# Same-engine ordering on the shared scratch buffer across weight preparation, hidden products and outputs, plus two marker semaphores on the Pool and Vector queues

A Trainium2 kernel in raw Bass, reviewed for correctness before it was run.

## The reference

~~~python
import numpy as np
import jax
import jax.numpy as jnp
def _softmax(x, axis=-1):
    return jax.nn.softmax(x, axis=axis)
def _gelu(x):
    return jax.nn.gelu(x, approximate=True)
def _silu(x):
    return jax.nn.silu(x)
def _sigmoid(x):
    return jax.nn.sigmoid(x)
def _layernorm(x, axis=-1, eps=1e-05):
    m = jnp.mean(x, axis=axis, keepdims=True)
    v = jnp.var(x, axis=axis, keepdims=True)
    return (x - m) / jnp.sqrt(v + eps)
def _scatter_add(tgt, idx, src, axis=0):
    return tgt.at[idx].add(src)
def _segment_sum(src, seg, n):
    return jax.ops.segment_sum(src, seg, n)
kernel_name = 'mk_recurrent_d1_jaxref_r4_6749d9'
def setup_inputs(seed: int=0):
    np.random.seed(seed)
    _w = jnp.asarray
    def _L0_attn_setup():
        import jax, jax.numpy as jnp
        import numpy as np
        D_MODEL = 512
        N_HEADS = 16
        HEAD_DIM = D_MODEL // N_HEADS
        SCALE = HEAD_DIM ** (-0.5)
        key = jax.random.key(seed)
        ks = jax.random.split(key, 9)
        B, L, D = (4, 1024, D_MODEL)
        s = 1.0 / np.sqrt(D)
        inp = {'x': jax.random.normal(ks[0], (B, L, D), dtype=jnp.float32)}
        inp['Wq'] = jax.random.normal(ks[1], (D, D), dtype=jnp.float32) * s
        inp['bq'] = jnp.zeros((D,), dtype=jnp.float32)
        inp['Wk'] = jax.random.normal(ks[2], (D, D), dtype=jnp.float32) * s
        inp['bk'] = jnp.zeros((D,), dtype=jnp.float32)
        inp['Wv'] = jax.random.normal(ks[3], (D, D), dtype=jnp.float32) * s
        inp['bv'] = jnp.zeros((D,), dtype=jnp.float32)
        inp['Wo'] = jax.random.normal(ks[4], (D, D), dtype=jnp.float32) * s
        inp['bo'] = jnp.zeros((D,), dtype=jnp.float32)
        return inp
    _L0_attn_in = _L0_attn_setup()
    def _L0_ffn_setup():
        import jax, jax.numpy as jnp
        import numpy as np
        HIDDEN = 512
        INTER = 2048
        SCALE = 64.0
        def fwht(x):
            orig_shape = x.shape
            n = orig_shape[-1]
            x = x.reshape(-1, n)
            h = 1
            while h < n:
                x = x.reshape(-1, n // (2 * h), 2, h)
                a, b = (x[:, :, 0, :], x[:, :, 1, :])
                x = jnp.stack([a + b, a - b], axis=2).reshape(-1, n)
                h *= 2
            return (x / jnp.sqrt(jnp.asarray(n, x.dtype))).reshape(orig_shape)
        key = jax.random.key(seed)
        ks = jax.random.split(key, 8)
        inp = jax.random.normal(ks[0], (4, 512, HIDDEN), dtype=jnp.float32)
        SU_ug = jnp.where(jax.random.bernoulli(ks[1], 0.5, (HIDDEN,)), 1.0, -1.0).astype(jnp.float32)
        SU_dp = jnp.where(jax.random.bernoulli(ks[2], 0.5, (INTER,)), 1.0, -1.0).astype(jnp.float32)
        Wscale_ug = jax.random.uniform(ks[3], (2 * INTER,), jnp.float32, 0.5, 1.5)
        Wscale_dp = jax.random.uniform(ks[4], (HIDDEN,), jnp.float32, 0.5, 1.5)
        W_up = jax.random.normal(ks[5], (INTER, HIDDEN), dtype=jnp.float32) * 0.02
        W_gate = jax.random.normal(ks[6], (INTER, HIDDEN), dtype=jnp.float32) * 0.02
        W_down = jax.random.normal(ks[7], (HIDDEN, INTER), dtype=jnp.float32) * 0.02
        return {'input': inp, 'SU_ug': SU_ug, 'SU_dp': SU_dp, 'Wscale_ug': Wscale_ug, 'Wscale_dp': Wscale_dp, 'W_up': W_up, 'W_gate': W_gate, 'W_down': W_down}
    _L0_ffn_in = _L0_ffn_setup()
    _d = {'L0_attn_x': _L0_attn_in['x'], 'L0_attn_Wq': _L0_attn_in['Wq'], 'L0_attn_bq': _L0_attn_in['bq'], 'L0_attn_Wk': _L0_attn_in['Wk'], 'L0_attn_bk': _L0_attn_in['bk'], 'L0_attn_Wv': _L0_attn_in['Wv'], 'L0_attn_bv': _L0_attn_in['bv'], 'L0_attn_Wo': _L0_attn_in['Wo'], 'L0_attn_bo': _L0_attn_in['bo'], 'L0_ffn_SU_ug': _L0_ffn_in['SU_ug'], 'L0_ffn_SU_dp': _L0_ffn_in['SU_dp'], 'L0_ffn_Wscale_ug': _L0_ffn_in['Wscale_ug'], 'L0_ffn_Wscale_dp': _L0_ffn_in['Wscale_dp'], 'L0_ffn_W_up': _L0_ffn_in['W_up'], 'L0_ffn_W_gate': _L0_ffn_in['W_gate'], 'L0_ffn_W_down': _L0_ffn_in['W_down']}
    _x0 = _d['L0_attn_x']
    _d['L0_attn_x'] = jax.random.normal(jax.random.fold_in(jax.random.key(seed), 1), (8, 512, 512), dtype=_x0.dtype)
    del _x0
    return _d
def reference(L0_attn_x, L0_attn_Wq, L0_attn_bq, L0_attn_Wk, L0_attn_bk, L0_attn_Wv, L0_attn_bv, L0_attn_Wo, L0_attn_bo, L0_ffn_SU_ug, L0_ffn_SU_dp, L0_ffn_Wscale_ug, L0_ffn_Wscale_dp, L0_ffn_W_up, L0_ffn_W_gate, L0_ffn_W_down):
    def _L0_attn_ref(x, Wq, bq, Wk, bk, Wv, bv, Wo, bo):
        import jax, jax.numpy as jnp
        import numpy as np
        D_MODEL = 512
        N_HEADS = 16
        HEAD_DIM = D_MODEL // N_HEADS
        SCALE = HEAD_DIM ** (-0.5)
        B, L, D = x.shape
        H, Hd = (N_HEADS, HEAD_DIM)
        q = jnp.einsum('bld,ed->ble', x, Wq) + bq
        k = jnp.einsum('bld,ed->ble', x, Wk) + bk
        v = jnp.einsum('bld,ed->ble', x, Wv) + bv
        phi_q = jax.nn.elu(q) + 1.0
        phi_k = jax.nn.elu(k) + 1.0
        phi_q = phi_q.reshape(B, L, H, Hd)
        phi_k = phi_k.reshape(B, L, H, Hd)
        v = v.reshape(B, L, H, Hd)
        kv_sum = jnp.cumsum(phi_k * v, axis=1)
        context = (phi_q * kv_sum).reshape(B, L, D) * SCALE
        return jnp.einsum('bld,ed->ble', context, Wo) + bo
    def _L0_ffn_ref(input, SU_ug, SU_dp, Wscale_ug, Wscale_dp, W_up, W_gate, W_down):
        import jax, jax.numpy as jnp
        import numpy as np
        HIDDEN = 512
        INTER = 2048
        SCALE = 64.0
        def fwht(x):
            orig_shape = x.shape
            n = orig_shape[-1]
            x = x.reshape(-1, n)
            h = 1
            while h < n:
                x = x.reshape(-1, n // (2 * h), 2, h)
                a, b = (x[:, :, 0, :], x[:, :, 1, :])
                x = jnp.stack([a + b, a - b], axis=2).reshape(-1, n)
                h *= 2
            return (x / jnp.sqrt(jnp.asarray(n, x.dtype))).reshape(orig_shape)
        n = SU_ug.shape[0]
        x = input.reshape(-1, n)
        x = fwht(x * SU_ug) / SCALE
        x_up = x @ W_up.T * (Wscale_ug[:INTER] * SCALE)
        x_gate = x @ W_gate.T * (Wscale_ug[INTER:] * SCALE)
        x = jax.nn.silu(x_gate) * x_up
        x = fwht(x * SU_dp) / SCALE
        x = x @ W_down.T * (Wscale_dp * SCALE)
        return x.reshape(input.shape)
    x = L0_attn_x
    xn = _layernorm(x, axis=-1)
    s = _L0_attn_ref(xn, L0_attn_Wq, L0_attn_bq, L0_attn_Wk, L0_attn_bk, L0_attn_Wv, L0_attn_bv, L0_attn_Wo, L0_attn_bo)
    g = _silu(_L0_ffn_ref(xn, L0_ffn_SU_ug, L0_ffn_SU_dp, L0_ffn_Wscale_ug, L0_ffn_Wscale_dp, L0_ffn_W_up, L0_ffn_W_gate, L0_ffn_W_down))
    x = x + s * g
    return x
_drawn_inputs = setup_inputs
def setup_inputs(seed=0):
    import zlib
    import numpy as np
    out = dict(_drawn_inputs(seed))
    spreads = {'L0_attn_bq': (0.0, 0.305),
     'L0_attn_bk': (0.0, 0.281),
     'L0_attn_bv': (0.0, 0.1),
     'L0_attn_bo': (0.0, 0.8)}
    factors = {}
    for name, (base, spread) in spreads.items():
        noise = np.random.default_rng([zlib.crc32(name.encode()), seed]).standard_normal(out[name].shape)
        drawn = base * np.exp(spread * noise) if base else spread * noise
        out[name] = jnp.asarray(drawn.astype(out[name].dtype))
    for name, factor in factors.items():
        out[name] = (out[name] * factor).astype(out[name].dtype)
    return out
~~~

## The kernel before

This version failed with a data race:

~~~text
RaceCondition: Single-core race (core 0)
WRITE(scratch) without proper synchronization with prior op READ(scratch) which is DVE instruction #84, but this WRITE is only synchronized with DVE instructions through #82.
Prior Instruction I-857 : DVE TensorTensor out=[dt.float32@w_ug_set+1024:[[16384, 128], [1, 1024]]] in=[dt.float32@scratch_set:[[4096, 128], [1, 1024]], dt.float32@scratch_set+1024:[[4096, 128], [1, 1024]]] op=AluOpType.subtract  update:S[flown]++1
Current Instruction I-858 : DVE TensorTensor out=[dt.float32@scratch_set:[[4096, 128], [1024, 2], [1, 512]]] in=[dt.float32@w_ug_set+8192:[[16384, 128], [1024, 2], [1, 512]], dt.float32@w_ug_set+8704:[[16384, 128], [1024, 2], [1, 512]]] op=AluOpType.add 
~~~

~~~python
from contextlib import ExitStack
import concourse.bass as bass
from concourse import mybir
F32 = mybir.dt.float32
F16 = mybir.dt.float16
I32 = mybir.dt.int32
ALU = mybir.AluOpType
ACT = mybir.ActivationFunctionType
AX_X = mybir.AxisListType.X
REDUCE_MAX = bass.bass_isa.ReduceOp.max
P = 128
CHUNKS, T, D = 8, 512, 512
F = 2048
HEAD_DIM = D // 16
KB = D // P
TB = T // P
NI = F // P
BLOCKS = F // 512
EPS = 1e-5
X_SCALE = 1024.0
TOP = 14
TINY = 27
EXPONENT = 0x7F800000
BK, BV, BQ, SU_UG, SU_DP, WS_GATE, WS_UP = 0, 4, 8, 12, 16, 32, 48
VECS = 64
K, V, Q, O = range(4)
M_SU_UG, M_SU_DP, M_WS_DP, M_UG, M_DOWN, M_COEF = 4, 5, 6, 7, 7 + 2 * BLOCKS, 8 + 2 * BLOCKS
MAXIMA = M_COEF + 1
GATE, UP = 0, 1
HI, LO = 0, 1
def build(nc, x, wk_t, wv_t, wq_t, wo_t, gate_t, up_t, down_t, vecs, rows, ident_in, hada_in, out):
    with ExitStack() as ctx:
        def sb(name, shape, dt=F32):
            return ctx.enter_context(nc.sbuf_tensor(name, shape, dt))
        def sem(name):
            return ctx.enter_context(nc.semaphore(name))
        w_attn = sb("w_attn", [P, 4, 2, KB, D], F16)
        w_ug = sb("w_ug", [P, 2 * BLOCKS * KB * 512])
        w_down = sb("w_down", [P, NI * D])
        ug_raw = w_ug[:, :].rearrange("p (m b k n) -> p m b k n", m=2, b=BLOCKS, k=KB)
        ug = w_ug[:, :].bitcast(F16).rearrange("p (m b k s n) -> p m b k s n", m=2, b=BLOCKS, k=KB, s=2)
        down_raw = w_down[:, :].rearrange("p (k n) -> p k n", k=NI)
        down = w_down[:, :].bitcast(F16).rearrange("p (k s n) -> p k s n", k=NI, s=2)
        x_ln = sb("x_ln", [P, TB, D])
        x_res = sb("x_res", [P, TB, D])
        xt = sb("xt", [P, 2, KB, T], F16)
        e_k, r_k = sb("e_k", [P, T]), sb("r_k", [P, T])
        e_q, r_q = sb("e_q", [P, T]), sb("r_q", [P, T])
        v_sb = sb("v_sb", [P, T])
        ctx_f = sb("ctx_f", [P, KB, T])
        ctx_s = sb("ctx_s", [P, 2, KB, T], F16)
        scratch = sb("scratch", [P, 4096])
        silu = scratch[:, 0:1024].rearrange("p (r n) -> p r n", r=2)
        gate_g = scratch[:, 1024:2048].rearrange("p (r n) -> p r n", r=2)
        h_s = scratch[:, 2048:3072].bitcast(F16).rearrange("p (r s n) -> p r s n", r=2, s=2)
        h_f = scratch[:, 3072:3584]
        s_f = scratch[:, 3584:4096]
        fly = scratch[:, 0:2048]
        raw_o = scratch[:, 2048:4096].rearrange("p (k n) -> p k n", k=KB)
        raw_attn = [ctx_f[:, :, :],
                    ctx_s[:, :, :, :].rearrange("p s k n -> p (s k n)").bitcast(F32)
                    .rearrange("p (k n) -> p k n", k=KB),
                    x_res[:, :, :], raw_o]
        vec = sb("vec", [P, VECS])
        row = sb("row", [P, 2, D])
        bo_row, ws_dp_row = row[:, 0, :], row[:, 1, :]
        ident = sb("ident", [P, P])
        hada = sb("hada", [P, P])
        amax = sb("amax", [P, MAXIMA])
        amax_all = sb("amax_all", [P, MAXIMA])
        pw = sb("pw", [P, NI])
        s_attn, i_attn = sb("s_attn", [P, 4]), sb("i_attn", [P, 4])
        s_ug, i_ug = sb("s_ug", [P, 2 * BLOCKS]), sb("i_ug", [P, 2 * BLOCKS])
        coef_ug = sb("coef_ug", [P, 2 * BLOCKS, KB])
        bound = sb("bound", [P, NI])
        s_h, i_h = sb("s_h", [P, NI]), sb("i_h", [P, NI])
        gate_out = sb("gate_out", [P, NI])
        up_out = sb("up_out", [P, NI])
        coef_down = sb("coef_down", [P, NI])
        s_d, i_d = sb("s_d", [P, 1]), sb("i_d", [P, 1])
        su2 = sb("su2", [P, 1])
        stats = sb("stats", [P, TB, 6])
        mean_var = sb("mean_var", [P, TB, 2])
        var_eps, rstd = sb("var_eps", [P, TB]), sb("rstd", [P, TB])
        minus_half = sb("minus_half", [P, TB])
        ctx_max, ctx_max_all = sb("ctx_max", [P, KB + 1]), sb("ctx_max_all", [P, 1])
        s_c, i_c, o_out = sb("s_c", [P, 1]), sb("i_c", [P, 1]), sb("o_out", [P, 1])
        ring = [ctx.enter_context(nc.psum_tensor(f"ring{i}", [P, 512], F32)) for i in range(4)]
        down_ps = [ctx.enter_context(nc.psum_tensor(f"down{i}", [P, 512], F32)) for i in range(TB)]
        consts_loaded = sem("consts_loaded")
        attn_raw_loaded = [sem(f"attn_raw_loaded{m}") for m in range(4)]
        ug_raw_loaded = [sem(f"ug_raw_loaded{b}") for b in range(BLOCKS)]
        down_raw_loaded = sem("down_raw_loaded")
        x_ln_loaded, x_res_loaded, out_stored = sem("x_ln_loaded"), sem("x_res_loaded"), sem("out_stored")
        prep_step = sem("prep_step")
        dve_step = sem("dve_step")
        half_set = sem("half_set")
        max_ready, max_all_ready = sem("max_ready"), sem("max_all_ready")
        attn_hi, attn_split = sem("attn_hi"), sem("attn_split")
        flown = sem("flown")
        hada_done, ffn_hi, ffn_split = sem("hada_done"), sem("ffn_hi"), sem("ffn_split")
        coef_ready = sem("coef_ready")
        var_ready, rstd_ready = sem("var_ready"), sem("rstd_ready")
        xn_ready, xp_done, xt_hi, xt_ready = sem("xn_ready"), sem("xp_done"), sem("xt_hi"), sem("xt_ready")
        qkv_done = sem("qkv_done")
        k_evicted, v_evicted, q_evicted = sem("k_evicted"), sem("v_evicted"), sem("q_evicted")
        v_used, ctx_made = sem("v_used"), sem("ctx_made")
        ctx_max_ready, ctx_max_all_ready, ctx_split = sem("ctx_max_ready"), sem("ctx_max_all_ready"), sem("ctx_split")
        gate_done, up_done = sem("gate_done"), sem("up_done")
        silu_ready, up_read, h_ready, down_step = sem("silu_ready"), sem("up_read"), sem("h_ready"), sem("down_step")
        gate_ready = sem("gate_ready")
        o_done, o_read, out_ready = sem("o_done"), sem("o_read"), sem("out_ready")
        block = ctx.enter_context(nc.Block())
        def tokens(i):
            return x[i, :, :].rearrange("(t p) d -> p t d", p=P)
        @block.sync
        def _(sp):
            def load_x_ln(c):
                sp.dma_start(x_ln[:, :, :], tokens(c)).then_inc(x_ln_loaded, 16)
            def load_x_res(c):
                sp.dma_start(x_res[:, :, :], tokens(c)).then_inc(x_res_loaded, 16)
            def store(c):
                for t in range(TB):
                    sp.wait_ge(out_ready, 4 * c + t + 1)
                    sp.dma_start(out[c, t * P:(t + 1) * P, :], x_res[:, t, :]).then_inc(out_stored, 16)
                sp.wait_ge(out_stored, 64 * c + 64)
            load_x_ln(0)
            sp.dma_start(vec[:, :], vecs).then_inc(consts_loaded, 16)
            sp.dma_start(ident[:, :], ident_in).then_inc(consts_loaded, 16)
            for m, w in ((K, wk_t), (V, wv_t), (Q, wq_t)):
                sp.dma_start(raw_attn[m], w.rearrange("(k p) n -> p k n", p=P)).then_inc(attn_raw_loaded[m], 16)
            sp.dma_start(hada[:, :], hada_in).then_inc(consts_loaded, 16)
            sp.dma_start(row[:, :, :], rows.partition_broadcast(P)).then_inc(consts_loaded, 16)
            sp.dma_start(raw_attn[O], wo_t.rearrange("(k p) n -> p k n", p=P)).then_inc(attn_raw_loaded[O], 16)
            for b in range(BLOCKS):
                for m, w in ((GATE, gate_t), (UP, up_t)):
                    sp.dma_start(ug_raw[:, m, b, :, :],
                                 w[:, b * 512:(b + 1) * 512].rearrange("(k p) n -> p k n", p=P)) \
                        .then_inc(ug_raw_loaded[b], 16)
            sp.dma_start(down_raw, down_t.rearrange("(k p) n -> p k n", p=P)).then_inc(down_raw_loaded, 16)
            sp.wait_ge(attn_split, 12)
            load_x_res(0)
            sp.wait_ge(xp_done, 4)
            load_x_ln(1)
            with sp.Fori(0, CHUNKS - 2) as c:
                sp.wait_ge(xp_done, 4 * c + 8)
                load_x_ln(c + 2)
                store(c)
                load_x_res(c + 1)
            store(CHUNKS - 2)
            load_x_res(CHUNKS - 1)
            store(CHUNKS - 1)
        @block.gpsimd
        def _(pool):
            pool.memset(minus_half[:, :], -0.5).then_inc(half_set, 1)
            pool.wait_ge(half_set, 1)
            def rstd_of(n):
                pool.wait_ge(var_ready, n + 1)
                pool.tensor_tensor(rstd[:, :], var_eps[:, :], minus_half[:, :], ALU.pow).then_inc(rstd_ready, 1)
            def ctx_max_of(c):
                pool.wait_ge(ctx_max_ready, c + 1)
                pool.partition_all_reduce(ctx_max_all[:, :], ctx_max[:, KB:KB + 1], P, REDUCE_MAX) \
                    .then_inc(ctx_max_all_ready, 1)
            def weight_max(n, a, b):
                pool.wait_ge(max_ready, n + 1)
                pool.partition_all_reduce(amax_all[:, a:b], amax[:, a:b], P, REDUCE_MAX) \
                    .then_inc(max_all_ready, 1)
            rstd_of(0)
            weight_max(0, K, O)
            weight_max(1, O, M_UG)
            ctx_max_of(0)
            for b in range(BLOCKS):
                weight_max(2 + b, M_UG + 2 * b, M_UG + 2 * b + 2)
            weight_max(2 + BLOCKS, M_DOWN, MAXIMA)
            rstd_of(1)
            with pool.Fori(1, CHUNKS - 1) as c:
                ctx_max_of(c)
                rstd_of(c + 1)
            ctx_max_of(CHUNKS - 1)
        @block.scalar
        def _(act):
            def split_attn(m):
                for k in range(KB):
                    act.activation(w_attn[:, m, HI, k, :], raw_attn[m][:, k, :], ACT.Copy,
                                   scale=s_attn[:, m:m + 1]).then_inc(attn_hi, 1)
            def xt_high(c):
                for k in range(KB):
                    act.wait_ge(xp_done, 4 * c + k + 1)
                    act.activation(xt[:, HI, k, :], ring[k][:, :], ACT.Copy).then_inc(xt_hi, 1)
            def evict_qkv(c):
                for f in range(KB):
                    for j, m in enumerate((K, V, Q)):
                        n = 3 * f + j
                        bank = ring[n % 4]
                        act.wait_ge(qkv_done, 12 * c + n + 1)
                        unscale = i_attn[:, m:m + 1]
                        if m == V:
                            if not (isinstance(c, int) and c == 0 and f == 0):
                                act.wait_ge(v_used, 4 * c + f)
                            act.activation(v_sb[:, :], bank[:, :], ACT.Identity,
                                           bias=vec[:, BV + f:BV + f + 1], scale=unscale).then_inc(v_evicted, 1)
                            continue
                        e, r, b, done = (e_k, r_k, BK, k_evicted) if m == K else (e_q, r_q, BQ, q_evicted)
                        if not (isinstance(c, int) and c == 0 and f == 0):
                            act.wait_ge(ctx_made, 4 * c + f)
                        act.activation(e[:, :], bank[:, :], ACT.Exp, bias=vec[:, b + f:b + f + 1], scale=unscale)
                        act.activation(r[:, :], bank[:, :], ACT.Relu, bias=vec[:, b + f:b + f + 1],
                                       scale=unscale).then_inc(done, 1)
            def silu_gates(c):
                for i in range(NI):
                    act.wait_ge(gate_done, 16 * c + i + 1)
                    if not (isinstance(c, int) and c == 0 and i < 2):
                        act.wait_ge(up_read, 16 * c + i - 1)
                    act.activation(silu[:, i % 2, :], ring[(12 + 2 * i) % 4][:, :], ACT.Silu,
                                   scale=gate_out[:, i:i + 1]).then_inc(silu_ready, 1)
            def silu_outs(c):
                act.wait_ge(down_step, 16 * c + 16)
                for t in range(TB):
                    if not (isinstance(c, int) and c == 0 and t < 2):
                        act.wait_ge(out_ready, 4 * c + t - 1)
                    act.activation(gate_g[:, t % 2, :], down_ps[t][:, :], ACT.Silu,
                                   scale=i_d[:, 0:1]).then_inc(gate_ready, 1)
            for n, m in enumerate((K, V, Q)):
                act.wait_ge(coef_ready, 1)
                split_attn(m)
            xt_high(0)
            evict_qkv(0)
            act.wait_ge(coef_ready, 2)
            split_attn(O)
            n = 0
            for b in range(BLOCKS):
                act.wait_ge(coef_ready, 3 + b)
                for m in (GATE, UP):
                    for k in range(KB):
                        act.wait_ge(hada_done, n + 1)
                        act.activation(ug[:, m, b, k, HI, :], down_ps[n % 4][:, :], ACT.Copy,
                                       scale=coef_ug[:, 2 * b + m, k:k + 1]).then_inc(ffn_hi, 1)
                        n += 1
            act.wait_ge(coef_ready, 3 + BLOCKS)
            silu_gates(0)
            xt_high(1)
            silu_outs(0)
            with act.Fori(1, CHUNKS - 1) as c:
                evict_qkv(c)
                silu_gates(c)
                xt_high(c + 1)
                silu_outs(c)
            evict_qkv(CHUNKS - 1)
            silu_gates(CHUNKS - 1)
            silu_outs(CHUNKS - 1)
        @block.vector
        def _(dve):
            class Chain:
                def __init__(self, counter, base):
                    self.counter, self.base, self.n = counter, base, 0
                def after(self, ins):
                    self.n += 1
                    ins.then_inc(self.counter, 1)
                    dve.wait_ge(self.counter, self.base + self.n)
            prep = Chain(prep_step, 0)
            def pow2(chain, src, factor, scale, inverse):
                t = pw[:, 0:src.free_size()]
                chain.after(dve.tensor_scalar(t, src, factor, None, ALU.mult))
                chain.after(dve.tensor_scalar(t.bitcast(I32), t.bitcast(I32), EXPONENT, None, ALU.bitwise_and))
                chain.after(dve.tensor_scalar(inverse.bitcast(I32), t.bitcast(I32), float(TINY << 23),
                                              -float(TOP << 23), ALU.max, ALU.add))
                chain.after(dve.tensor_scalar(scale.bitcast(I32), inverse.bitcast(I32), -1.0,
                                              float(254 << 23), ALU.mult, ALU.add))
            def absmax(dst, src):
                return dve.tensor_reduce(dst, src, AX_X, ALU.max, apply_absolute_value=True)
            def flat(ap):
                return ap.rearrange("p k n -> p (k n)")
            def ln_stats(c, chain):
                dve.wait_ge(x_ln_loaded, 16 * c + 16)
                for t in range(TB):
                    last = dve.bn_stats(stats[:, t, :], x_ln[:, t, :])
                chain.after(last)
                for t in range(TB):
                    last = dve.bn_aggr(mean_var[:, t, :], stats[:, t, :])
                chain.after(last)
                dve.tensor_scalar(var_eps[:, :], mean_var[:, :, 1], EPS, None, ALU.add).then_inc(var_ready, 1)
            def ln_scale(c, chain):
                dve.wait_ge(rstd_ready, c + 1)
                chain.after(dve.tensor_scalar(rstd[:, :], rstd[:, :], X_SCALE, None, ALU.mult))
            def normalise(t):
                dve.tensor_scalar(x_ln[:, t, :], x_ln[:, t, :], mean_var[:, t, 0:1], rstd[:, t:t + 1],
                                  ALU.subtract, ALU.mult).then_inc(xn_ready, 1)
            def xt_low(c):
                for k in range(KB):
                    dve.wait_ge(xt_hi, 4 * c + k + 1)
                    dve.tensor_tensor(xt[:, LO, k, :], ring[k][:, :], xt[:, HI, k, :], ALU.subtract) \
                        .then_inc(xt_ready, 1)
            def attention(c, chain):
                for f in range(KB):
                    dve.wait_ge(k_evicted, 4 * c + f + 1)
                    chain.after(dve.scalar_tensor_tensor(e_k[:, :], e_k[:, :], 1.0, r_k[:, :], ALU.min, ALU.add))
                    dve.wait_ge(v_evicted, 4 * c + f + 1)
                    dve.tensor_tensor(e_k[:, :], e_k[:, :], v_sb[:, :], ALU.mult).then_inc(v_used, 1)
                    dve.wait_ge(v_used, 4 * c + f + 1)
                    dve.tensor_tensor_scan(r_k[:, :], e_k[:, :], e_k[:, :], 0.0, ALU.add, ALU.bypass)
                    dve.wait_ge(q_evicted, 4 * c + f + 1)
                    chain.after(dve.scalar_tensor_tensor(e_q[:, :], e_q[:, :], 1.0, r_q[:, :], ALU.min, ALU.add))
                    dve.tensor_tensor(ctx_f[:, f, :], e_q[:, :], r_k[:, :], ALU.mult).then_inc(ctx_made, 1)
                    dve.wait_ge(ctx_made, 4 * c + f + 1)
                    last = absmax(ctx_max[:, f:f + 1], ctx_f[:, f, :])
                chain.after(last)
                dve.tensor_reduce(ctx_max[:, KB:KB + 1], ctx_max[:, 0:KB], AX_X, ALU.max).then_inc(ctx_max_ready, 1)
            def ctx_scale(c, chain):
                dve.wait_ge(ctx_max_all_ready, c + 1)
                pow2(chain, ctx_max_all[:, 0:1], 1.0, s_c[:, :], i_c[:, :])
                chain.after(dve.tensor_scalar(o_out[:, :], i_c[:, :], i_attn[:, O:O + 1], HEAD_DIM ** -0.5,
                                              ALU.mult, ALU.mult))
            def split_ctx(f, chain):
                chain.after(dve.tensor_scalar(ctx_s[:, HI, f, :], ctx_f[:, f, :], s_c[:, 0:1], None, ALU.mult))
                dve.scalar_tensor_tensor(ctx_s[:, LO, f, :], ctx_f[:, f, :], s_c[:, 0:1], ctx_s[:, HI, f, :],
                                         ALU.mult, ALU.subtract).then_inc(ctx_split, 1)
            def hidden(c, i, chain):
                dve.wait_ge(silu_ready, 16 * c + i + 1)
                dve.wait_ge(up_done, 16 * c + i + 1)
                dve.scalar_tensor_tensor(h_f, ring[(13 + 2 * i) % 4][:, :], up_out[:, i:i + 1], silu[:, i % 2, :],
                                         ALU.mult, ALU.mult).then_inc(up_read, 1)
                dve.wait_ge(up_read, 16 * c + i + 1)
                if not (isinstance(c, int) and c == 0 and i < 2):
                    dve.wait_ge(down_step, 16 * c + i - 1)
                chain.after(dve.tensor_copy(h_s[:, i % 2, HI, :], h_f))
                dve.tensor_tensor(h_s[:, i % 2, LO, :], h_f, h_s[:, i % 2, HI, :], ALU.subtract).then_inc(h_ready, 1)
            def outputs(c, chain):
                for t in range(TB):
                    dve.wait_ge(o_done, 4 * c + t + 1)
                    dve.scalar_tensor_tensor(s_f, ring[t][:, :], o_out[:, 0:1], bo_row, ALU.mult, ALU.add) \
                        .then_inc(o_read, 1)
                    dve.wait_ge(o_read, 4 * c + t + 1)
                    dve.wait_ge(gate_ready, 4 * c + t + 1)
                    chain.after(dve.tensor_tensor(s_f, s_f, gate_g[:, t % 2, :], ALU.mult))
                    if t == 0:
                        dve.wait_ge(x_res_loaded, 16 * c + 16)
                    dve.tensor_tensor(x_res[:, t, :], x_res[:, t, :], s_f, ALU.add).then_inc(out_ready, 1)
            def feed_forward(c, chain, last):
                for i in range(NI):
                    hidden(c, i, chain)
                    if i == 1:
                        ctx_scale(c, chain)
                    if 2 <= i < 2 + KB:
                        split_ctx(i - 2, chain)
                    if not last and i == 6:
                        ln_stats(c + 1, chain)
                    if not last and i == 8:
                        ln_scale(c + 1, chain)
                    if not last and 9 <= i < 9 + TB:
                        normalise(i - 9)
                if not last:
                    xt_low(c + 1)
                outputs(c, chain)
            ln_stats(0, prep)
            for m in (K, V, Q):
                dve.wait_ge(attn_raw_loaded[m], 16)
                last = absmax(amax[:, m:m + 1], flat(raw_attn[m]))
            last.then_inc(max_ready, 1)
            ln_scale(0, prep)
            for t in range(TB):
                normalise(t)
            dve.wait_ge(max_all_ready, 1)
            pow2(prep, amax_all[:, K:O], 1.0, s_attn[:, K:O], i_attn[:, K:O])
            dve.tensor_scalar(i_attn[:, K:O], i_attn[:, K:O], 1.0 / X_SCALE, None, ALU.mult).then_inc(coef_ready, 1)
            def split_attn(n, m):
                for k in range(KB):
                    dve.wait_ge(attn_hi, 4 * n + k + 1)
                    dve.scalar_tensor_tensor(w_attn[:, m, LO, k, :], raw_attn[m][:, k, :], s_attn[:, m:m + 1],
                                             w_attn[:, m, HI, k, :], ALU.mult, ALU.subtract).then_inc(attn_split, 1)
            for n, m in enumerate((K, V, Q)):
                split_attn(n, m)
            xt_low(0)
            dve.wait_ge(consts_loaded, 64)
            dve.wait_ge(attn_raw_loaded[O], 16)
            absmax(amax[:, O:O + 1], flat(raw_attn[O]))
            absmax(amax[:, M_SU_UG:M_SU_UG + 1], vec[:, SU_UG:SU_UG + KB])
            absmax(amax[:, M_SU_DP:M_SU_DP + 1], vec[:, SU_DP:SU_DP + NI])
            absmax(amax[:, M_WS_DP:M_WS_DP + 1], ws_dp_row).then_inc(max_ready, 1)
            chain = Chain(dve_step, 0)
            attention(0, chain)
            dve.wait_ge(max_all_ready, 2)
            pow2(prep, amax_all[:, O:O + 1], 1.0, s_attn[:, O:O + 1], i_attn[:, O:O + 1])
            prep.after(dve.tensor_tensor(su2[:, :], amax_all[:, M_SU_UG:M_SU_UG + 1],
                                         amax_all[:, M_SU_UG:M_SU_UG + 1], ALU.mult))
            prep.after(dve.tensor_tensor(bound[:, :], vec[:, WS_GATE:WS_GATE + NI], vec[:, WS_UP:WS_UP + NI], ALU.mult))
            dve.tensor_scalar(bound[:, :], bound[:, :], su2[:, 0:1], float(D * D), ALU.mult, ALU.mult) \
                .then_inc(coef_ready, 1)
            split_attn(3, O)
            def butterfly(src, dst, half):
                a = src.rearrange("p (a two b) n -> p a two b n", two=2, b=half)
                d = dst.rearrange("p (a two b) n -> p a two b n", two=2, b=half)
                dve.tensor_tensor(d[:, :, 0], a[:, :, 0], a[:, :, 1], ALU.add)
                return dve.tensor_tensor(d[:, :, 1], a[:, :, 0], a[:, :, 1], ALU.subtract)
            fly_ug = fly.rearrange("p (k n) -> p k n", k=KB)
            fly_down = fly.rearrange("p (k n) -> p k n", k=NI)
            n = 0
            for b in range(BLOCKS):
                dve.wait_ge(ug_raw_loaded[b], 32)
                for m in (GATE, UP):
                    c0 = M_UG + 2 * b + m
                    last = absmax(amax[:, c0:c0 + 1], flat(ug_raw[:, m, b, :, :]))
                last.then_inc(max_ready, 1)
                for m in (GATE, UP):
                    prep.after(butterfly(ug_raw[:, m, b, :, :], fly_ug, 1))
                    butterfly(fly_ug, ug_raw[:, m, b, :, :], 2).then_inc(flown, 1)
                dve.wait_ge(max_all_ready, 3 + b)
                prep.after(dve.tensor_scalar(pw[:, 2:4], amax_all[:, M_UG + 2 * b:M_UG + 2 * b + 2],
                                             amax_all[:, M_SU_UG:M_SU_UG + 1], None, ALU.mult))
                pow2(prep, pw[:, 2:4], float(D), s_ug[:, 2 * b:2 * b + 2], i_ug[:, 2 * b:2 * b + 2])
                for m in (GATE, UP):
                    last = dve.tensor_scalar(coef_ug[:, 2 * b + m, :], vec[:, SU_UG:SU_UG + KB],
                                             s_ug[:, 2 * b + m:2 * b + m + 1], None, ALU.mult)
                last.then_inc(coef_ready, 1)
                dve.wait_ge(coef_ready, 3 + b)
                four = slice(4 * b, 4 * b + 4)
                prep.after(dve.tensor_scalar(bound[:, four], bound[:, four],
                                             amax_all[:, M_UG + 2 * b:M_UG + 2 * b + 1],
                                             amax_all[:, M_UG + 2 * b + 1:M_UG + 2 * b + 2], ALU.mult, ALU.mult))
                unscale = D ** -0.5 / X_SCALE
                dve.tensor_scalar(gate_out[:, four], vec[:, WS_GATE + 4 * b:WS_GATE + 4 * b + 4],
                                  i_ug[:, 2 * b:2 * b + 1], unscale, ALU.mult, ALU.mult)
                prep.after(dve.tensor_scalar(up_out[:, four], vec[:, WS_UP + 4 * b:WS_UP + 4 * b + 4],
                                             i_ug[:, 2 * b + 1:2 * b + 2], unscale, ALU.mult, ALU.mult))
                for m in (GATE, UP):
                    for k in range(KB):
                        dve.wait_ge(ffn_hi, n + 1)
                        dve.scalar_tensor_tensor(ug[:, m, b, k, LO, :], down_ps[n % 4][:, :],
                                                 coef_ug[:, 2 * b + m, k:k + 1], ug[:, m, b, k, HI, :],
                                                 ALU.mult, ALU.subtract).then_inc(ffn_split, 1)
                        n += 1
            pow2(prep, bound[:, :], 1.0, s_h[:, :], i_h[:, :])
            prep.after(dve.tensor_tensor(up_out[:, :], up_out[:, :], s_h[:, :], ALU.mult))
            prep.after(dve.tensor_tensor(coef_down[:, :], vec[:, SU_DP:SU_DP + NI], i_h[:, :], ALU.mult))
            absmax(amax[:, M_COEF:M_COEF + 1], coef_down[:, :])
            dve.wait_ge(down_raw_loaded, 16)
            absmax(amax[:, M_DOWN:M_DOWN + 1], w_down[:, :]).then_inc(max_ready, 1)
            for g in range(4):
                cols = down_raw[:, :, g * P:(g + 1) * P]
                for src, dst, half in ((cols, fly_down, 1), (fly_down, cols, 2), (cols, fly_down, 4)):
                    prep.after(butterfly(src, dst, half))
                last = butterfly(fly_down, cols, 8)
                if g < 3:
                    prep.after(last)
            last.then_inc(flown, 1)
            dve.wait_ge(max_all_ready, 3 + BLOCKS)
            prep.after(dve.tensor_tensor(pw[:, 4:5], amax_all[:, M_COEF:M_COEF + 1],
                                         amax_all[:, M_WS_DP:M_WS_DP + 1], ALU.mult))
            prep.after(dve.tensor_tensor(pw[:, 4:5], pw[:, 4:5], amax_all[:, M_DOWN:M_DOWN + 1], ALU.mult))
            pow2(prep, pw[:, 4:5], float(F), s_d[:, :], i_d[:, :])
            prep.after(dve.tensor_scalar(coef_down[:, :], coef_down[:, :], s_d[:, 0:1], None, ALU.mult))
            dve.tensor_scalar(i_d[:, :], i_d[:, :], F ** -0.5, None, ALU.mult).then_inc(coef_ready, 1)
            for k in range(NI):
                dve.wait_ge(hada_done, n + 1)
                prep.after(dve.scalar_tensor_tensor(h_f, down_ps[n % 4][:, :], coef_down[:, k:k + 1], ws_dp_row,
                                                    ALU.mult, ALU.mult))
                prep.after(dve.tensor_copy(down[:, k, HI, :], h_f))
                dve.tensor_tensor(down[:, k, LO, :], h_f, down[:, k, HI, :], ALU.subtract).then_inc(ffn_split, 1)
                n += 1
            feed_forward(0, chain, False)
            steps = chain.n
            with dve.Fori(1, CHUNKS - 1) as c:
                chain = Chain(dve_step, c * steps)
                attention(c, chain)
                feed_forward(c, chain, False)
                assert chain.n == steps
            chain = Chain(dve_step, (CHUNKS - 1) * steps)
            attention(CHUNKS - 1, chain)
            feed_forward(CHUNKS - 1, chain, True)
        @block.tensor
        def _(pe):
            def product(bank, pairs):
                for n, (lhs, rhs) in enumerate(pairs):
                    mm = pe.matmul(bank[:, :], lhs, rhs, start=(n == 0), stop=(n == len(pairs) - 1))
                return mm
            def transposes(c):
                pe.wait_ge(xn_ready, 4 * c + 4)
                for k in range(KB):
                    if not (isinstance(c, int) and c == 0):
                        if k % 2 == 0:
                            pe.wait_ge(silu_ready, 16 * c - 1 + k // 2)
                        else:
                            pe.wait_ge(up_read, 16 * c - 1 + k // 2)
                    for t in range(TB):
                        mm = pe.transpose(ring[k][:, t * P:(t + 1) * P], x_ln[:, t, k * P:(k + 1) * P], ident[:, :])
                    mm.then_inc(xp_done, 1)
            def qkv(c):
                pe.wait_ge(xt_ready, 4 * c + 4)
                for f in range(KB):
                    for j, m in enumerate((K, V, Q)):
                        n = 3 * f + j
                        if n < 4:
                            if not (isinstance(c, int) and c == 0):
                                pe.wait_ge(o_read, 4 * c - 4 + n + 1)
                        else:
                            before = (n - 4) // 3
                            pe.wait_ge((k_evicted, v_evicted, q_evicted)[(n - 4) % 3], 4 * c + before + 1)
                        if isinstance(c, int) and c == 0 and f == 0:
                            pe.wait_ge(attn_split, 4 * j + 4)
                        cols = slice(f * P, (f + 1) * P)
                        pairs = []
                        for k in range(KB):
                            w_hi, w_lo = w_attn[:, m, HI, k, cols], w_attn[:, m, LO, k, cols]
                            pairs += [(w_hi, xt[:, HI, k, :]), (w_hi, xt[:, LO, k, :]), (w_lo, xt[:, HI, k, :])]
                        product(ring[n % 4], pairs).then_inc(qkv_done, 1)
            def gate_or_up(c, i, m):
                n = 2 * i + m
                if n < 4:
                    pe.wait_ge((k_evicted, v_evicted, q_evicted)[(8 + n) % 3], 4 * c + (8 + n) // 3 + 1)
                else:
                    pe.wait_ge(silu_ready if m == GATE else up_read, 16 * c + i - 1)
                if isinstance(c, int) and c == 0 and i % 4 == 0:
                    pe.wait_ge(ffn_split, 8 * (i // 4) + 4 * m + 4)
                cols = slice(i % 4 * P, (i % 4 + 1) * P)
                pairs = []
                for k in range(KB):
                    w_hi, w_lo = ug[:, m, i // 4, k, HI, cols], ug[:, m, i // 4, k, LO, cols]
                    pairs += [(w_hi, xt[:, HI, k, :]), (w_hi, xt[:, LO, k, :]), (w_lo, xt[:, HI, k, :])]
                product(ring[(12 + n) % 4], pairs).then_inc(gate_done if m == GATE else up_done, 1)
            def down_product(c, i):
                if i == 0:
                    if isinstance(c, int) and c == 0:
                        pe.wait_ge(ffn_split, 2 * BLOCKS * KB + NI)
                    else:
                        pe.wait_ge(gate_ready, 4 * c)
                pe.wait_ge(h_ready, 16 * c + i + 1)
                for t in range(TB):
                    cols = slice(t * P, (t + 1) * P)
                    pairs = ((h_s[:, i % 2, HI, cols], down[:, i, HI, :]), (h_s[:, i % 2, HI, cols], down[:, i, LO, :]),
                             (h_s[:, i % 2, LO, cols], down[:, i, HI, :]))
                    for n, (lhs, rhs) in enumerate(pairs):
                        mm = pe.matmul(down_ps[t][:, :], lhs, rhs, start=(i == 0 and n == 0),
                                       stop=(i == NI - 1 and n == 2))
                mm.then_inc(down_step, 1)
            def out_product(c, last):
                pe.wait_ge(ctx_split, 4 * c + 4)
                if isinstance(c, int) and c == 0:
                    pe.wait_ge(attn_split, 16)
                for t in range(TB):
                    if not last:
                        pe.wait_ge(xt_ready, 4 * c + 4 + t + 1)
                    elif t % 2 == 0:
                        pe.wait_ge(silu_ready, 16 * c + 15 + t // 2)
                    else:
                        pe.wait_ge(up_read, 16 * c + 15 + t // 2)
                    cols = slice(t * P, (t + 1) * P)
                    pairs = []
                    for f in range(KB):
                        c_hi, c_lo = ctx_s[:, HI, f, cols], ctx_s[:, LO, f, cols]
                        pairs += [(c_hi, w_attn[:, O, HI, f, :]), (c_hi, w_attn[:, O, LO, f, :]),
                                  (c_lo, w_attn[:, O, HI, f, :])]
                    product(ring[t], pairs).then_inc(o_done, 1)
            def feed_forward(c, last):
                for i in range(NI):
                    gate_or_up(c, i, GATE)
                    gate_or_up(c, i, UP)
                    if i >= 1:
                        down_product(c, i - 1)
                if not last:
                    transposes(c + 1)
                down_product(c, NI - 1)
                out_product(c, last)
            pe.wait_ge(consts_loaded, 64)
            transposes(0)
            qkv(0)
            n = 0
            for b in range(BLOCKS):
                for m in (GATE, UP):
                    pe.wait_ge(flown, 2 * b + m + 1)
                    for k in range(KB):
                        if n >= 4:
                            pe.wait_ge(ffn_split, n - 3)
                        pe.matmul(down_ps[n % 4][:, :], hada[:, :], ug_raw[:, m, b, k, :], start=True, stop=True) \
                            .then_inc(hada_done, 1)
                        n += 1
            pe.wait_ge(flown, 2 * BLOCKS + 1)
            for k in range(NI):
                pe.wait_ge(ffn_split, n - 3)
                pe.matmul(down_ps[n % 4][:, :], hada[:, :], down_raw[:, k, :], start=True, stop=True) \
                    .then_inc(hada_done, 1)
                n += 1
            feed_forward(0, False)
            with pe.Fori(1, CHUNKS - 1) as c:
                qkv(c)
                feed_forward(c, False)
            qkv(CHUNKS - 1)
            feed_forward(CHUNKS - 1, True)
def kernel(**inputs):
    import numpy as np
    import concourse.bacc as bacc
    from concourse.bass_utils import run_bass_kernel_spmd
    def part(name):
        return np.asarray(inputs[name])
    def by_partition(v):
        return np.asarray(v).reshape(-1, P).T
    hadamard = np.ones((1, 1), np.float32)
    while hadamard.shape[0] < P:
        hadamard = np.block([[hadamard, hadamard], [hadamard, -hadamard]])
    ws_ug = part("L0_ffn_Wscale_ug")
    arrays = {
        "x": part("L0_attn_x"),
        "wk_t": part("L0_attn_Wk").T, "wv_t": part("L0_attn_Wv").T, "wq_t": part("L0_attn_Wq").T,
        "wo_t": part("L0_attn_Wo").T,
        "gate_t": part("L0_ffn_W_gate").T, "up_t": part("L0_ffn_W_up").T, "down_t": part("L0_ffn_W_down").T,
        "vecs": np.concatenate([by_partition(v) for v in (
            part("L0_attn_bk"), part("L0_attn_bv"), part("L0_attn_bq"), part("L0_ffn_SU_ug"),
            part("L0_ffn_SU_dp"), ws_ug[F:], ws_ug[:F])], axis=1),
        "rows": np.stack([part("L0_attn_bo"), part("L0_ffn_Wscale_dp")]),
        "ident": np.eye(P, dtype=np.float32),
        "hadamard": hadamard,
    }
    arrays = {f"in_{k}": np.ascontiguousarray(v) for k, v in arrays.items()}
    nc = bacc.Bacc("TRN2", target_bir_lowering=False, num_devices=1)
    args = [nc.dram_tensor(k, v.shape, mybir.dt.from_np(v.dtype), kind="ExternalInput").ap()
            for k, v in arrays.items()]
    args.append(nc.dram_tensor("out", (CHUNKS, T, D), F32, kind="ExternalOutput").ap())
    build(nc, *args)
    r = run_bass_kernel_spmd(nc, [arrays], core_ids=[0])
    return r.results[0]["out"]
~~~

## The change

The Vector engine reuses regions of `scratch` (`fly`, `h_f`, `s_f`) for successive values. Each reuse is now meant to wait until the previous instruction that read the region has completed. The waits reuse counters that already exist: `flown`, `ffn_split`, `h_ready` and `out_ready`. Two sequencer increments, `pool_passed` and `dve_passed`, stand between a loop-dependent wait and the `partition_all_reduce` or `bn_aggr` that follows it.

~~~diff
--- before.py
+++ after.py
@@ -94,8 +94,9 @@
         x_ln_loaded, x_res_loaded, out_stored = sem("x_ln_loaded"), sem("x_res_loaded"), sem("out_stored")
         prep_step = sem("prep_step")
         dve_step = sem("dve_step")
         half_set = sem("half_set")
+        pool_passed, dve_passed = sem("pool_passed"), sem("dve_passed")
         max_ready, max_all_ready = sem("max_ready"), sem("max_all_ready")
         attn_hi, attn_split = sem("attn_hi"), sem("attn_split")
         flown = sem("flown")
         hada_done, ffn_hi, ffn_split = sem("hada_done"), sem("ffn_hi"), sem("ffn_split")
@@ -158,8 +159,9 @@
                 pool.wait_ge(var_ready, n + 1)
                 pool.tensor_tensor(rstd[:, :], var_eps[:, :], minus_half[:, :], ALU.pow).then_inc(rstd_ready, 1)
             def ctx_max_of(c):
                 pool.wait_ge(ctx_max_ready, c + 1)
+                pool.sem_inc(pool_passed, 1)
                 pool.partition_all_reduce(ctx_max_all[:, :], ctx_max[:, KB:KB + 1], P, REDUCE_MAX) \
                     .then_inc(ctx_max_all_ready, 1)
             def weight_max(n, a, b):
                 pool.wait_ge(max_ready, n + 1)
@@ -274,8 +276,9 @@
                 dve.wait_ge(x_ln_loaded, 16 * c + 16)
                 for t in range(TB):
                     last = dve.bn_stats(stats[:, t, :], x_ln[:, t, :])
                 chain.after(last)
+                dve.sem_inc(dve_passed, 1)
                 for t in range(TB):
                     last = dve.bn_aggr(mean_var[:, t, :], stats[:, t, :])
                 chain.after(last)
                 dve.tensor_scalar(var_eps[:, :], mean_var[:, :, 1], EPS, None, ALU.add).then_inc(var_ready, 1)
@@ -316,8 +319,10 @@
                                          ALU.mult, ALU.subtract).then_inc(ctx_split, 1)
             def hidden(c, i, chain):
                 dve.wait_ge(silu_ready, 16 * c + i + 1)
                 dve.wait_ge(up_done, 16 * c + i + 1)
+                if not (isinstance(c, int) and c == 0 and i == 0):
+                    dve.wait_ge(h_ready, 16 * c + i)
                 dve.scalar_tensor_tensor(h_f, ring[(13 + 2 * i) % 4][:, :], up_out[:, i:i + 1], silu[:, i % 2, :],
                                          ALU.mult, ALU.mult).then_inc(up_read, 1)
                 dve.wait_ge(up_read, 16 * c + i + 1)
                 if not (isinstance(c, int) and c == 0 and i < 2):
@@ -326,8 +331,10 @@
                 dve.tensor_tensor(h_s[:, i % 2, LO, :], h_f, h_s[:, i % 2, HI, :], ALU.subtract).then_inc(h_ready, 1)
             def outputs(c, chain):
                 for t in range(TB):
                     dve.wait_ge(o_done, 4 * c + t + 1)
+                    if not (isinstance(c, int) and c == 0 and t == 0):
+                        dve.wait_ge(out_ready, 4 * c + t)
                     dve.scalar_tensor_tensor(s_f, ring[t][:, :], o_out[:, 0:1], bo_row, ALU.mult, ALU.add) \
                         .then_inc(o_read, 1)
                     dve.wait_ge(o_read, 4 * c + t + 1)
                     dve.wait_ge(gate_ready, 4 * c + t + 1)
@@ -400,8 +407,10 @@
                     c0 = M_UG + 2 * b + m
                     last = absmax(amax[:, c0:c0 + 1], flat(ug_raw[:, m, b, :, :]))
                 last.then_inc(max_ready, 1)
                 for m in (GATE, UP):
+                    if b or m:
+                        dve.wait_ge(flown, 2 * b + m)
                     prep.after(butterfly(ug_raw[:, m, b, :, :], fly_ug, 1))
                     butterfly(fly_ug, ug_raw[:, m, b, :, :], 2).then_inc(flown, 1)
                 dve.wait_ge(max_all_ready, 3 + b)
                 prep.after(dve.tensor_scalar(pw[:, 2:4], amax_all[:, M_UG + 2 * b:M_UG + 2 * b + 2],
@@ -433,8 +442,9 @@
             prep.after(dve.tensor_tensor(coef_down[:, :], vec[:, SU_DP:SU_DP + NI], i_h[:, :], ALU.mult))
             absmax(amax[:, M_COEF:M_COEF + 1], coef_down[:, :])
             dve.wait_ge(down_raw_loaded, 16)
             absmax(amax[:, M_DOWN:M_DOWN + 1], w_down[:, :]).then_inc(max_ready, 1)
+            dve.wait_ge(flown, 2 * BLOCKS)
             for g in range(4):
                 cols = down_raw[:, :, g * P:(g + 1) * P]
                 for src, dst, half in ((cols, fly_down, 1), (fly_down, cols, 2), (cols, fly_down, 4)):
                     prep.after(butterfly(src, dst, half))
@@ -450,13 +460,15 @@
             prep.after(dve.tensor_scalar(coef_down[:, :], coef_down[:, :], s_d[:, 0:1], None, ALU.mult))
             dve.tensor_scalar(i_d[:, :], i_d[:, :], F ** -0.5, None, ALU.mult).then_inc(coef_ready, 1)
             for k in range(NI):
                 dve.wait_ge(hada_done, n + 1)
+                dve.wait_ge(ffn_split, n)
                 prep.after(dve.scalar_tensor_tensor(h_f, down_ps[n % 4][:, :], coef_down[:, k:k + 1], ws_dp_row,
                                                     ALU.mult, ALU.mult))
                 prep.after(dve.tensor_copy(down[:, k, HI, :], h_f))
                 dve.tensor_tensor(down[:, k, LO, :], h_f, down[:, k, HI, :], ALU.subtract).then_inc(ffn_split, 1)
                 n += 1
+            dve.wait_ge(ffn_split, n)
             feed_forward(0, chain, False)
             steps = chain.n
             with dve.Fori(1, CHUNKS - 1) as c:
                 chain = Chain(dve_step, c * steps)
~~~

## The check

The check is the build for the chip, then a run in the instruction-level simulator with its race detector on. The run must end, and the outputs must be finite and agree with the reference within bounds. The ways it can end:

A. it passes
B. a data race: two accesses to the same memory (SBUF, PSUM or DRAM) that nothing orders, a PSUM bank conflict among them
C. a semaphore race: a wait that different increments can meet, or an increment or clear that is not ordered with a wait and can change what the wait sees
D. deadlock or hang: instructions wait on each other for ever, whether the build finds the cycle, the simulator stops, or the run times out
E. NaN or inf turns up in an output or on the way
F. wrong values: finite, but they differ from the reference by more than the check allows
G. a read of memory that was never written or still holds another tile's data, or an access out of bounds
H. the build refuses the kernel: no space, an operand or instruction that the hardware rules do not allow, or a check of the builder such as low-precision accumulation
I. the chip stops the program with an error

## The review, before the run

The detector does not accept program order between two Vector instructions, but a completed increment on a Vector compute instruction covers everything earlier on that engine ("synchronized with DVE instructions through #82"). Each Vector-to-Vector reuse therefore needs a wait on some later increment.

**`fly` (scratch 0:2048).**
- The reported pair was the GATE second butterfly reading `fly_ug` and the UP first butterfly writing it. `dve.wait_ge(flown, 2 * b + m)` asks for 1 at (0, UP), 2 at (1, GATE), up to 7 at (3, UP). Each value is the increment of the previous second butterfly.
- Before the down stage, `wait_ge(flown, 2 * BLOCKS)` asks for 8, and 8 have been issued. Inside that stage, `prep.after(last)` for g < 3 covers reuse.
- ACT overwrites the region as `silu` and `gate_g` only after `coef_ready` 7, which follows the last butterfly.

**`h_f` (3072:3584).**
- In the down split, n runs from 32 to 47. `wait_ge(ffn_split, n)` needs 32 at first, and the blocks gave 4·8 = 32. The closing wait is for 48.
- In `hidden`, `wait_ge(h_ready, 16 * c + i)` is the previous LO subtraction. At i = 0 of a later chunk it is index 15 of the chunk before. The counter is already due from the same queue, so this cannot block for ever.

**`s_f` (3584:4096).** `wait_ge(out_ready, 4 * c + t)` is the previous `x_res` addition. It holds across chunks, where t = 0 asks for 4c.

**`h_s`, `silu`, `gate_g`.**
- `down_step` 16c+i-1 frees `h_s[i%2]` after product i-2.
- `up_read` 16c+i-1 frees the silu slot.
- `out_ready` 4c+t-1 frees the gate slot.

**Other Vector reuse.**
- `pw`, `bound`, `coef_down`, `s_c`, `o_out` and `rstd` are all separated by `prep.after` or `chain.after`.
- `gate_out` is followed by a chained `up_out`.
- `tensor_tensor_scan` into `r_k` is covered by the chained `e_q` step before `ctx_f` reads it.
- `ctx_s` is rewritten after `outputs` of the previous chunk waited for `o_done` 4c.

**Chain count.** Attention adds 9, hidden 16, `ctx_scale` 5, `split_ctx` 4, `ln_stats` 2, `ln_scale` 1 and outputs 4, giving 41. Bases c·41 match, and the new waits do not pass through `after`, so the assertion holds.

**PSUM.**
- Four `ring` and four `down_ps` tensors fill eight banks.
- Gate i uses bank 0 or 2 and up i uses bank 1 or 3.
- `transposes` waits 16c-1+k//2, exactly the last reader of bank k.
- `out_product` waits for `xt_ready`, and the next `qkv` waits for `o_read`.
- `down_product` at i = 0 waits for `ffn_split` 48, or for `gate_ready` 4c.

**DMA.** `x_ln` is reloaded after `xp_done` 4c+8. `x_res` is reloaded after `out_stored` 64c+64, the sum of all four stores. Shared DMA semaphores are waited for at full totals.

**Progress.** PE runs transposes(c+1), down(15), out. The transposes need `up_read` 16c+16, which comes before `hidden(15)` waits for `down_step` 16c+14, and that count is already met. Pool order (`ctx_max_of(c)`, `rstd_of(c+1)`) matches the Vector order.

**Numerics.**
- `min(exp, 1) + relu` is elu+1.
- The Hadamard factors as H4⊗H128 and H16⊗H128.
- Scales are powers of two that keep fp16 below 2^15. `bound` follows from the norm of a layer-normalised row.
- `i_h`, `s_d` and `i_d` cancel correctly, and the three-term hi/lo products keep near-fp32 accuracy.

**Uninitialised reads.** Each reduced `amax` range is fully written before its `max_ready`.

**Least trusted.** The least certain lines are `pool.sem_inc(pool_passed, 1)` and `dve.sem_inc(dve_passed, 1)`. Nothing waits on either semaphore, so they cannot block or race. They do move a register-valued wait off the following instruction. `bn_stats` after the `x_ln_loaded` wait and `tensor_tensor_scan` after `v_used` have no such marker. If the builder limited which instructions may carry such a wait, those two would be next. The earlier version contained them and still reached simulation, which counts against a refusal. The code after Vector instruction #84 has not yet been run under the detector, so a missed pair remains possible.

A 0.75, B 0.08, C 0.03, D 0.03, E 0.01, F 0.03, G 0.01, H 0.05, I 0.01

Forecast: A

## The result

The version passed the check.

## Why

**What the earlier run settles.** The printed race is between I-857, the second butterfly's subtraction, which reads `scratch`, and I-858, the next first butterfly's addition, which writes it. I-858 reads `w_ug` at +8192, where the UP half begins (4·4·512 floats), so the pair is GATE then UP in block 0. The detector counted synchronisation "through #82", while the read was #84. The order in which one queue issues did not count; a wait on the reader's increment, or on a later one of that engine, was needed.

**`fly`.** `dve.wait_ge(flown, 2 * b + m)` gives that wait. It asks for 1, 3, 5 and 7 before UP and for 2, 4 and 6 before the later GATE steps, each value already due from the queue. The UP waits carry the weight. Before a GATE step, and before the down stage with `dve.wait_ge(flown, 2 * BLOCKS)`, `prep.after` steps already lie in between.

**`h_f` in the down split.** `hada_done` for n+1 does not order the reuse, because PE needs only `ffn_split` n-3 to produce it. `dve.wait_ge(ffn_split, n)` does: before step n exactly n increments are due (32 from the blocks, then one per k). A value of n+1 would wait for an increment that stands later in the same queue, and the queue would stop.

**From the down split to `hidden(0, 0)`.** The `h_ready` wait is skipped there. PE's last Hadamard product waits for `ffn_split` 44 and its first gate and up products for 4 and 8, so `up_done` does not imply 48. The closing `dve.wait_ge(ffn_split, n)`, with n = 48, orders the last LO read before the new write. Without it the same kind of race should appear (not run).

**`h_f` between hidden steps.** PE issues `gate_or_up(c, i, UP)` before `down_product(c, i - 1)`, so `up_done` does not show that LO subtraction i-1 has finished. `ctx_scale`, `split_ctx`, `ln_stats` and `ln_scale` happen to cover some trips. Others, such as 0 to 1 or 14 to 15, have nothing between. `dve.wait_ge(h_ready, 16 * c + i)` covers every trip.

**`s_f`.** The `gate_ready` wait comes after the write of `s_f`, and PE's `o_done` does not depend on the `out_ready` increments of its own chunk. `dve.wait_ge(out_ready, 4 * c + t)` orders the previous `x_res` addition first. For t = 0 of a later chunk, chained steps cover it as well.

**Counts.** The new waits do not go through `after`, so the chain stays at 41 steps in each chunk before the last and the bases `c * steps` still hold. Adding chain steps in chunk 0 alone or in the loop body alone would have broken the assertion.

**Not settled.** No run shows the version with the `scratch` waits but without `pool_passed` and `dve_passed`. Nothing waits on either, so they add no order between engines. The earlier version reached the race detector without them. Whether they were needed is open. The `hidden`, `outputs` and down-split pairs were never seen to fail, so their need is read from the code.

## On a chip

No chip run is shown. The Trainium skill's page "ScalarE: Activation LUTs" reports measured `exp` errors of up to 165 ULP on trn2, and nothing shown says whether the simulator reproduces those tables, so the margin of `ACT.Exp` and `ACT.Silu` on a chip is open. The ordering rests on semaphores in the code, but the simulator ran one timing only.

## The review in hindsight

The forecast was right. The deciding step was to read "synchronized with DVE instructions through #82" as the detector's rule and then apply it to each region of `scratch`: "Each Vector-to-Vector reuse therefore needs a wait on some later increment." It put numbers on `flown`, `ffn_split`, `h_ready` and `out_ready`, tied each count to an increment earlier in the same queue, and showed that the chain of 41 is unaffected.

One real gap is that it treats all the new waits alike. It does not say which are the only order between two accesses (UP's `flown`, `ffn_split` 33 to 48, `h_ready` at trips with nothing between, `out_ready` inside a chunk) and which repeat an order that chained steps already give. That work would have shown why `up_done`, `hada_done` and `gate_ready` do not help.

It rightly left the need for the two marker increments open, and rightly noted that the earlier version reached simulation without them. The pass does not explain them either.

## What to carry to other kernels

When a race report names two instructions of one engine, look at every buffer that engine writes again, not only at the named pair. For each reuse, find the wait on a completion increment carried by the last reader or by a later instruction of the same compute engine, and check that a wait on another engine's counter really implies that reader has finished. A `sem_inc` with neither a wait for the earlier engine work nor an explicit drain before it does not show that this work has finished (the Trainium skill's page "PSUM — Partial Sum Buffer"), and if the reader is a DMA, the full count of that DMA shows that it has finished, not a partial one. A wait on the engine's own counter must ask only for increments earlier in its queue. The Trainium skill's page "VectorE: DVE Perf Modes" likewise states that the pipeline drain does not make a same-engine read-after-write safe; the pair reported here is a write after a read, which that page does not measure.
